# A change to a kernel

A Trainium2 kernel in raw Bass. Each change is traced through the code before it is run; then its result is given, and at the end why.

## The inputs

From the reference program:

~~~python
kernel_name = 'mk_macaron_d1_jaxref_r4_7e7b45'
_drawn_inputs = setup_inputs
def setup_inputs(seed: int=0):
    np.random.seed(seed)
    _w = jnp.asarray
    def _L0_attn_setup():
        import jax, jax.numpy as jnp
        import numpy as np
        DT = 0.01
        DAMP_MIN = 0.0005
        BATCH, SEQ, D_IN, N_STATE = (16, 512, 256, 128)
        key = jax.random.key(seed)
        k1, k2, k3, k4, k5 = jax.random.split(key, 5)
        u = jax.random.normal(k1, (BATCH, SEQ, D_IN), jnp.float32)
        A_real = jnp.minimum(jax.random.normal(k2, (N_STATE,), jnp.float32) * 0.1 - DAMP_MIN, -DAMP_MIN)
        A_imag = jax.random.normal(k3, (N_STATE,), jnp.float32)
        B = jax.random.normal(k4, (N_STATE, D_IN), jnp.float32) * 0.02
        C = jax.random.normal(k5, (D_IN, N_STATE), jnp.float32) * 0.02
        return {'u': u, 'A_real': A_real, 'A_imag': A_imag, 'B': B, 'C': C}
    _L0_attn_in = _L0_attn_setup()
    def _L0_ffn_setup():
        import jax, jax.numpy as jnp
        import numpy as np
        B, S, D, E, F = (2, 512, 256, 8, 1024)
        key = jax.random.key(seed)
        ks = jax.random.split(key, 4)
        return {'hidden_states': jax.random.normal(ks[0], (B, S, D), dtype=jnp.float32), 'Wr': jax.random.normal(ks[1], (D, E), dtype=jnp.float32) * (1.0 / np.sqrt(D)), 'W1': jax.random.normal(ks[2], (E, D, F), dtype=jnp.float32) * (1.0 / np.sqrt(D)), 'b1': jnp.zeros((E, F), dtype=jnp.float32), 'W2': jax.random.normal(ks[3], (E, F, D), dtype=jnp.float32) * (1.0 / np.sqrt(F)), 'b2': jnp.zeros((E, D), dtype=jnp.float32)}
    _L0_ffn_in = _L0_ffn_setup()
    _d = {'L0_attn_u': _L0_attn_in['u'], 'L0_attn_A_real': _L0_attn_in['A_real'], 'L0_attn_A_imag': _L0_attn_in['A_imag'], 'L0_attn_B': _L0_attn_in['B'], 'L0_attn_C': _L0_attn_in['C'], 'L0_ffn_Wr': _L0_ffn_in['Wr'], 'L0_ffn_W1': _L0_ffn_in['W1'], 'L0_ffn_b1': _L0_ffn_in['b1'], 'L0_ffn_W2': _L0_ffn_in['W2'], 'L0_ffn_b2': _L0_ffn_in['b2']}
    _x0 = _d['L0_attn_u']
    _d['L0_attn_u'] = jax.random.normal(jax.random.fold_in(jax.random.key(seed), 1), (1, 4096, 256), dtype=_x0.dtype)
    del _x0
    return _d
def setup_inputs(seed=0):
    import zlib
    import numpy as np
    out = dict(_drawn_inputs(seed))
    spreads = {'L0_ffn_b1': (0.0, 0.279), 'L0_ffn_b2': (0.0, 0.1)}
    factors = {}
    for name, (base, spread) in spreads.items():
        noise = np.random.default_rng([zlib.crc32(name.encode()), seed]).standard_normal(out[name].shape)
        drawn = base * np.exp(spread * noise) if base else spread * noise
        out[name] = jnp.asarray(drawn.astype(out[name].dtype))
    for name, factor in factors.items():
        out[name] = (out[name] * factor).astype(out[name].dtype)
    return out
~~~

## The kernel

This version passes the check below. Parts that the changes do not touch are left out, as marked.

~~~python
from contextlib import ExitStack
import concourse.bass as bass
from concourse import mybir
F32 = mybir.dt.float32
F16 = mybir.dt.float16
BF16 = mybir.dt.bfloat16
I32 = mybir.dt.int32
U32 = mybir.dt.uint32
U8 = mybir.dt.uint8
ALU = mybir.AluOpType
ACT = mybir.ActivationFunctionType
AX = mybir.AxisListType.X
ABSMAX = bass.bass_isa.ReduceOp.absmax
P = 128
T = 4096
D = 256
DC = D // P
E = 8
F = 1024
FC = F // P
N = 128
NJ = T // P
CH = 512
CT = CH // P
NC = T // CH
NT = NJ + E - 1
LATE = 4
AHEAD = 4
XS = 5
GR = 8
RING = 6
EPS = 1e-5
DT = 0.01
BIG = 8192.0
SX = 2.0 ** 10
TOP = 2.0 ** 14
HB = float(D)
EXPONENT = 0x7F800000
TINY = 1e-30
WE = DC * F
WB = 2 * WE * 2
LAG = 4
TURNS = NT // RING
def hold(engine, held, sem, value):
    engine.wait_ge(sem, value)
    if not isinstance(value, int):
        engine.sem_inc(held, 1)
def tile(turn, k):
    turn, k = turn + k // RING, k % RING
    return turn * RING + k, k, turn
def over_tiles(engine, step):
    for k in range(RING):
        step(0, k)
    with engine.Fori(1, TURNS) as it:
        for k in range(RING):
            step(it, k)
    for k in range(NT - TURNS * RING):
        step(TURNS, k)
def chunk(turn, k):
    turn, k = turn + k // 2, k % 2
    return turn * 2 + k, k, turn
def before(q, end):
    return not isinstance(q, int) or q < end
def has(q, n):
    return not isinstance(q, int) or q >= n
class Chain:
    def __init__(self, engine, sem, held=None):
        self.engine, self.sem, self.held = engine, sem, held
        self.n = 0
        self.turns = 0
    def link(self, instruction):
        instruction.then_inc(self.sem, 1)
        self.n += 1
        hold(self.engine, self.held, self.sem, self.turns + self.n)
# ... lines 75 to 87 left out
def macaron(nc, A):
    u, out = A["L0_attn_u"][0], A["out"][0]
    x1_dram = nc.dram_tensor("x_after_ffn1", [T, D], F32, kind="Internal").ap()
    rec_dram = {ph: nc.dram_tensor(f"records_{ph}", [T, 4], F32, kind="Internal").ap() for ph in (1, 2)}
    x2_dram = nc.dram_tensor("x_after_ssm", [T, D], F32, kind="Internal").ap()
    ctx = ExitStack()
    with ctx:
        def sb(name, shape, dt=F32):
            return ctx.enter_context(nc.sbuf_tensor(name, shape, dt))
        def sem(name):
            return ctx.enter_context(nc.semaphore(name))
        ARENA = 15872
        big = sb("weights_arena", [P, 2 * E * WB + 4 * ARENA], U8)
        iota_r = sb("iota_r", [P, P])
        part = sb("part", [P, 1])
# ... lines 103 to 135 left out
        nmean = sb("nmean", [P, 2, CT])
        sorti = sb("sorti", [P, NT, 3], I32)
        eid = sb("eid", [P, NT], I32)
        woff = sb("woff", [P, NT], I32)
        def view(at, *shape, dt=F32):
            size = 1
            for s in shape:
                size *= s
            words = size // 2 if dt in (F16, BF16) else size
            assert at + words <= ARENA
            a = big[:, 2 * E * WB + 4 * at:2 * E * WB + 4 * (at + words)].bitcast(dt)
            names = "abcd"[:len(shape)]
            if len(shape) == 1:
                return a
            return a.rearrange("p (" + " ".join(names) + ") -> p " + " ".join(names),
                               **{n: s for n, s in zip(names, shape)})
        xc = [view(8192 + k * CT * D, CT, D) for k in range(2)]
        xnc = [view(10240 + k * CT * D, CT, D) for k in range(2)]
        xtc = view(12288, DC, CH)
        sval = view(8192, NJ, 2, NT, dt=BF16)
        q1 = view(9472, NJ, NT, dt=BF16)
        onerow = view(10240, NJ, P, dt=BF16)
        rt = [view(14336 + 256 * k, E * NJ) for k in range(6)]
        hb = [view(k * 1024, FC, P) for k in range(2)]
        hs = [view(2048 + k * 1024, 2, FC, P, dt=F16) for k in range(2)]
        xg = [view(4096 + k * D, D) for k in range(RING)]
        xng = [view(5632 + k * D, D) for k in range(2)]
        xts = [view(6144 + k * 256, 2, DC, P, dt=F16) for k in range(2)]
        og = [view(6656 + k * D, D) for k in range(2)]
        b2b = view(7168, E * D)
        xs = [view(k * CT * D, CT, D) for k in range(XS)]
        uns = [view(5120 + k * CT * D, CT, D) for k in range(2)]
# ... lines 168 to 183 left out
        bank = [ctx.enter_context(nc.psum_tensor(f"bank{k}", [P, 512], F32)) for k in range(8)]
# ... lines 185 to 220 left out
        S = {}
        for ph in (1, 2):
            S[ph] = {k: sem(f"{k}_{ph}") for k in (
                "diff exps onehot counts rec_ready rec_stored q1 starts pos row rowused sorted_sb b2in xn turned "
                "xt_hi xt m1 gelu h_hi hsplit m2 o_chain o").split()}
            S[ph]["gath"] = [sem(f"gath{k}_{ph}") for k in range(RING)]
            S[ph]["scat"] = [sem(f"scat{k}_{ph}") for k in range(RING)]
# ... lines 228 to 237 left out
        ENTRY = NC // 2
        def in_slot(k):
            return len(range(k, NT, RING))
        def at(q, n):
            return bass.ds(q * n, n)
        def weight_parts(e, which):
            a = big[:, bass.ds(e * (2 * WB) + which * WB, WB)].bitcast(F16)
            if which == 0:
                a = a.rearrange("p (h w) -> p h w", h=2)
            else:
                a = a.rearrange("p (f h d) -> p h f d", f=FC, h=2)
            return a[:, 0], a[:, 1]
        def pool_splits(k, which):
            return {(0, 0): 0, (1, 0): 1, (1, 1): 2}.get((k, which))
        def raw(e, which):
            a = big[:, bass.ds(e * (2 * WB) + (which + LAG) * WB, WB)].bitcast(F32)
            return a if which == 0 else a.rearrange("p (f d) -> p f d", f=FC)
        braw = view(14336, D)
# ... lines 256 to 258 left out
        NPAR = 6
        block = ctx.enter_context(nc.Block())
        @block.sync
        def _(sp):
            def load_x(turn, k):
                c, k, turn = chunk(turn, k)
                if has(c, 2):
                    sp.wait_ge(a_xn, c - 1)
                sp.dma_start(xc[k], u_chunks[bass.ds(c, 1)].squeeze(0)).then_inc(xload[k], 16)
            def load_weights(turn, k):
                e, k, turn = chunk(turn, k)
                if has(e, 2):
                    sp.wait_ge(w_max, 2 * e - 2)
                for which, W in enumerate((W1, W2)):
                    sp.dma_start(big[:, bass.ds(e * (2 * WB) + (which + LAG) * WB, WB)].bitcast(F32)
                                 .rearrange("p (c f) -> p c f", c=W.shape[2]),
                                 W[bass.ds(e, 1)].squeeze(0)).then_inc(wload[2 * k + which], 16)
            def entry(turn, k):
                c = chunk(turn, k)[0]
                if before(c, NC - 1):
                    load_weights(turn, k + 1)
                if before(c, NC - 2):
                    load_x(turn, k + 2)
# ... lines 282 to 291 left out
            def load_b2(ph):
                sp.wait_ge(S[ph]["sorted_sb"], 1)
                if ph == 1:
                    sp.wait_ge(w_lo, 3 * E // 2)
                    sp.wait_ge(w_lo_dve, E // 2)
                sp.dma_start(b2b, A["L0_ffn_b2"].rearrange("e d -> (e d)").partition_broadcast(P)) \
                    .then_inc(S[ph]["b2in"], 16)
            def store_records(ph):
                sp.wait_ge(S[ph]["rec_ready"], 1)
                sp.dma_start(rec_dram[ph].rearrange("(p j) k -> p j k", p=P), records[:]).then_inc(S[ph]["rec_stored"], 16)
# ... lines 302 to 307 left out
            for c in range(NC):
                sp.wait_ge(s_x2, c + 1)
                sp.dma_start(x2_chunks[c], xs[c % XS]).then_inc(s_store[c % XS], 16)
                new = c - 1 + XS
                if c >= 1 and new < NC:
                    sp.wait_ge(s_store[new % XS], 16 * (new // XS))
                    sp.wait_ge(s_xn3, c)
# ... lines 315 to 320 left out
        def _(pool):
# ... lines 322 to 326 left out
            def inv_std(slot, means, to, by, ready, n, done):
                hold(pool, pool_held, ready, n)
                chain.link(pool.tensor_tensor(to, ve[:, slot, :], mhalf[:], ALU.pow))
                pool.tensor_tensor(by, means, to, ALU.mult).then_inc(done, 1)
            def entry_std(turn, k):
                c, k, turn = chunk(turn, k)
                if has(c, 2):
                    hold(pool, pool_held, a_xn, c - 1)
                inv_std(k, nmean[:, k], rstd[:, at(c, CT)], shift[:, at(c, CT)], a_stats, c + 1, a_nb)
            def low_parts(turn, k):
                e, k, turn = chunk(turn, k)
                for which in range(2):
                    n = pool_splits(k, which)
                    if n is None:
                        continue
                    hi, lo = weight_parts(e, which)
                    hold(pool, pool_held, w_ws, turn * 3 + n + 1)
                    pool.tensor_tensor(lo, raw(e, which), hi, ALU.subtract).then_inc(w_lo, 1)
            def entry(turn, k):
                c = chunk(turn, k)[0]
                if before(c, NC - 1):
                    entry_std(turn, k + 1)
                hold(pool, pool_held, w_max, 2 * c + 2)
                pool.partition_all_reduce(wall2[:, k, :], wmax2[:, k, :], P, ABSMAX).then_inc(w_all, 1)
                if has(c, 1):
                    low_parts(turn, k - 1)
# ... lines 353 to 359 left out
            def ffn(ph, src, dst):
                s = S[ph]
                table = src
                hold(pool, pool_held, s["q1"], 1)
                pool.tensor_tensor(sval[:, :, 0, :], q1, tile_start[:].unsqueeze(2).to_broadcast([P, NJ, NT]), ALU.mult) \
                    .then_inc(s["starts"], 1)
                hold(pool, pool_held, s["sorted_sb"], 1)
# ... lines 367 to 372 left out
                def fetch(q):
                    k = q % RING
                    if q >= RING:
                        pool.wait_ge(s["o"], q - RING + 1 + AHEAD)
                    for to, source, index in ((xg[k], table, 0), (recf[:, k, :], rec_dram[ph], 1)):
                        if index == 1 and q == 0:
                            pool.wait_ge(s["rec_stored"], 16)
                        pool.indirect_dma_start(to, None, source, bass.IndirectOffsetOnAxis(
                            ap=sorti[:, q, index:index + 1].bitcast(U32), axis=0)).then_inc(s["gath"][k], 16)
                def scatter(q):
                    pool.wait_ge(s["o"], q + 1 + AHEAD)
                    pool.indirect_dma_start(dst, bass.IndirectOffsetOnAxis(ap=sorti[:, q, 2:3].bitcast(U32), axis=0),
                                            og[q % 2], None, bounds_check=T - 1, oob_is_err=False) \
                        .then_inc(s["scat"][q % RING], 16)
                for q in range(RING):
                    fetch(q)
                for q in range(NT):
                    scatter(q)
                    if q + RING < NT:
                        fetch(q + RING)
            ffn(1, u, x1_dram)
# ... lines 394 to 402 left out
                    pool.tensor_tensor(hr[c % 2], aa[:, 0, :], aa[:, 1, :], ALU.add).then_inc(s_hr, 1)
                if c + 2 < NC:
                    n = c + 2
                    if n >= 2:
                        hold(pool, pool_held, s_un, n - 1)
                    inv_std(n % 2, nm[:, n % 2, :], rs[:, n % 2, :], nb[:, n % 2, :], s_stats, n + 1, s_nb)
                if 0 <= c + 1 < NC:
                    hold(pool, pool_held, s_gs, c + 2)
                    if c >= 0:
                        hold(pool, pool_held, s_zi, c + 1)
                    pool.tensor_tensor(mod[:, 1, :], gs, turn[:, 1, :], ALU.mult).then_inc(s_mi, 1)
                if c >= 1:
                    d = c - 1
                    if d >= 2:
                        hold(pool, pool_held, s_xn3, d - 1)
                    inv_std(2 + d % 2, nmean[:, d % 2], rstd[:, d * CT:(d + 1) * CT], shift[:, d * CT:(d + 1) * CT],
                            s_st3, d + 1, s_nb3)
            ffn(2, x2_dram, out)
        @block.scalar
        def _(act):
            def normalise(src, dst, biases, scales, ready, n, done):
                hold(act, act_held, ready, n)
                for i in range(CT):
                    last = act.activation(dst[:, i, :], src[:, i, :], ACT.Identity, bias=biases(i), scale=scales(i))
                last.then_inc(done, 1)
            def entry_rows(turn, k):
                c, k, turn = chunk(turn, k)
                if has(c, 2):
                    hold(act, act_held, a_t, c - 1)
                normalise(xc[k], xnc[k], lambda i: shift[:, bass.ds(c * CT + i, 1)],
                          lambda i: rstd[:, bass.ds(c * CT + i, 1)], a_nb, c + 1, a_xn)
            def entry(turn, k):
                c = chunk(turn, k)[0]
                if before(c, NC - 1):
                    entry_rows(turn, k + 1)
                hold(act, act_held, a_t, c + 1)
                if has(c, 1):
                    hold(act, act_held, a_lg, c)
                for d in range(DC):
                    last = act.copy(xtc[:, d, :], bank[2 * k + d][:])
                last.then_inc(a_xt, 1)
                hold(act, act_held, w_sc, c + 1)
                for which in range(2):
                    hi, lo = weight_parts(c, which)
                    src = raw(c, which)
                    scale = wscale[:, bass.ds(c * 2 + which, 1)]
                    n = pool_splits(k, which)
                    if has(c, 2):
                        if n is None:
                            hold(act, act_held, w_lo_dve, turn)
                        else:
                            hold(act, act_held, w_lo, turn * 3 + n - 2)
                    act.activation(hi, src, ACT.Copy, scale=scale).then_inc(w_hi, 1)
                    if n is not None:
                        act.activation(src, src, ACT.Copy, scale=scale).then_inc(w_ws, 1)
            entry_rows(0, 0)
            Chain(act, None).over_chunks(entry)
            def ffn(ph):
                s = S[ph]
                act.wait_ge(s["diff"], 1)
                act.activation(rt[1], rt[0], ACT.Exp).then_inc(s["exps"], 1)
                act.activation(spare[:], mhalf[:, 0:1], ACT.Gelu)
                act.sem_inc(s["gelu"], AHEAD)
                act.wait_ge(s["sorted_sb"], 1)
                act.wait_ge(inv_done, 1)
                def norm(turn, k):
                    q, k, turn = tile(turn, k)
                    if has(q, 2):
                        act.wait_ge(s["turned"], q - 1)
                    act.wait_ge(s["gath"][k], turn * 32 + 32)
                    act.activation(xng[k % 2], xg[k], ACT.Identity, bias=recf[:, k, 0:1], scale=recf[:, k, 1:2]) \
                        .then_inc(s["xn"], 1)
                def step(turn, k):
                    ahead = (turn, k + 2)
                    q, k, turn = tile(turn, k)
                    if not isinstance(q, int) or q + 2 < NT:
                        norm(*ahead)
                    e = act.value_load(eid[0:1, at(q, 1)], min_val=0, max_val=E - 1)
                    for half in range(2):
                        act.wait_ge(s["m1"], q * 2 + half + 1)
                        if isinstance(q, int) and (q, half) == (NT - 2, 0):
                            act.sem_inc(s["xn"], 1)
                        if half == 0 and (not isinstance(q, int) or q >= 2):
                            act.wait_ge(s["hsplit"], q * 2 - 2)
                        for f in range(half * 4, half * 4 + 4):
                            src = bank[2 * (k % 2) + half][:, (f % 4) * P:(f % 4 + 1) * P]
                            last = act.activation(hb[k % 2][:, f, :], src, ACT.Gelu,
                                                  bias=b1t[:, bass.ds(e * FC + f, 1)], scale=inv1[:, bass.ds(e, 1)])
                        last.then_inc(s["gelu"], 1)
                norm(0, 0)
                norm(0, 1)
                over_tiles(act, step)
            ffn(1)
            act.activation(spare[:], mhalf[:, 0:1], ACT.Exp)
            for c in range(-2, NC + 2):
                if 0 <= c + 1 < NC:
                    act.wait_ge(s_ut, c + 2)
                    if c >= 0:
                        act.wait_ge(s_g, c + 1)
                    for d in range(DC):
                        last = act.copy(uts[:, d, :], bank[d][:])
                    last.then_inc(s_uts, 1)
                if c >= 2:
                    d3 = c - 2
                    if d3 >= 2:
                        act.wait_ge(s_t3, d3 - 1)
                    normalise(xs[d3 % XS], xn3[d3 % 2], lambda i: shift[:, d3 * CT + i:d3 * CT + i + 1],
                              lambda i: rstd[:, d3 * CT + i:d3 * CT + i + 1], s_nb3, d3 + 1, s_xn3)
                if 0 <= c + 1 < NC:
                    act.wait_ge(s_g, c + 2)
                    if c >= 0:
                        act.wait_ge(s_mi, c + 1)
                        act.wait_ge(s_in, c + 1)
                    act.copy(gs, bank[4][:]).then_inc(s_gs, 1)
                if c >= 2:
                    act.wait_ge(s_t3, d3 + 1)
                    if d3 >= 1:
                        act.wait_ge(s_lg, d3)
                    for d in range(DC):
                        last = act.copy(xt3[:, d, :], bank[2 + d][:])
                    last.then_inc(s_xt3, 1)
                for n in {-2: (0, 1), -1: ()}.get(c, (c + 2,) if c + 2 < NC else ()):
                    if n >= 2:
                        act.wait_ge(s_ut, n - 1)
                    normalise(xs[n % XS], uns[n % 2], lambda i: nb[:, n % 2, i:i + 1],
                              lambda i: rs[:, n % 2, i:i + 1], s_nb, n + 1, s_un)
            ffn(2)
        @block.vector
        def _(dve):
            chain = Chain(dve, dve_chain, dve_held)
            link = chain.link
            dve.wait_ge(iota_done, 2)
            dve.tensor_copy(iota_r[:], iota_i[:])
            link(dve.tensor_copy(part[:], part_i[:]))
            dve.tensor_scalar(ident[:], iota_r[:], part[:], None, ALU.is_equal).then_inc(const_done, 1)
            dve.tensor_scalar(earlier[:], iota_r[:], part[:], None, ALU.is_gt)
            dve.memset(ones[:], 1.0)
            dve.memset(one[:], 1.0)
            dve.tensor_scalar(rev[:], iota_r[:, 0:E], -1.0, float(E), ALU.mult, ALU.add)
            dve.tensor_scalar(tile_start[:], iota_r[:, 0:NJ], float(P), -BIG, ALU.mult, ALU.add)
            dve.tensor_copy(iota_b[:], iota_r[:])
            dve.memset(records[:, :, 3], 0.0)
            def row_stats(src, k, means, done):
                for i in range(CT):
                    last = dve.bn_stats(stats[:, k, i, :], src[:, i, :])
                link(last)
                for i in range(CT):
                    last = dve.bn_aggr(mv[:, k, i, :], stats[:, k, i, :])
                link(last)
                dve.tensor_scalar(means, mv[:, k, :, 0], -1.0, None, ALU.mult)
                dve.tensor_scalar(ve[:, k, :], mv[:, k, :, 1], EPS, None, ALU.add).then_inc(done, 1)
            def entry_stats(turn, k):
                c, k, turn = chunk(turn, k)
                dve.wait_ge(xload[k], turn * 16 + 16)
                if has(c, 2):
                    dve.wait_ge(a_nb, c - 1)
                row_stats(xc[k], k, nmean[:, k], a_stats)
            def entry_logits(turn, k):
                c, k, turn = chunk(turn, k)
                dve.wait_ge(a_lg, c + 1)
                dve.tensor_copy(logits[:, at(c, CT), :],
                                bank[6 + k][:, 0:CT * E].rearrange("p (i e) -> p i e", e=E)).then_inc(a_lgsb, 1)
            def entry(turn, k):
# ... lines 566 to 568 left out
                for which in range(2):
                    dve.wait_ge(wload[2 * k + which], turn * 16 + 16)
                    dve.tensor_reduce(wmax2[:, k, which:which + 1],
                                      big[:, bass.ds(c * (2 * WB) + (which + LAG) * WB, WB)].bitcast(F32),
                                      AX, ALU.max, apply_absolute_value=True).then_inc(w_max, 1)
                if has(c, 1):
                    entry_logits(turn, k - 1)
                if k == 1:
                    hi, lo = weight_parts(c - 1, 1)
                    dve.wait_ge(w_hi, 2 * c)
                    dve.scalar_tensor_tensor(lo, raw(c - 1, 1), wscale[:, bass.ds(c * 2 - 1, 1)], hi,
                                             ALU.mult, ALU.subtract).then_inc(w_lo_dve, 1)
                two = at(c, 2)
# ... lines 582 to 618 left out
            def double(n):
                c0, s0 = turn[:, 0, 0:n], turn[:, 1, 0:n]
                cn, sn = turn[:, 0, n - 1:n], turn[:, 1, n - 1:n]
                dve.tensor_scalar(back[:, 0, 0:n], s0, sn, None, ALU.mult)
                link(dve.tensor_scalar(back[:, 1, 0:n], c0, sn, None, ALU.mult))
                dve.scalar_tensor_tensor(turn[:, 0, n:2 * n], c0, cn, back[:, 0, 0:n], ALU.mult, ALU.subtract)
                link(dve.scalar_tensor_tensor(turn[:, 1, n:2 * n], s0, cn, back[:, 1, 0:n], ALU.mult, ALU.add))
            def readout(part):
                col_a, col_b, how = (0, 1, ALU.subtract) if part == 0 else (1, 0, ALU.add)
                tmp = aa[:, part, :]
                link(dve.tensor_scalar(tmp, turn[:, col_b, :], col(15), None, ALU.mult))
                link(dve.scalar_tensor_tensor(back[:, part, :], turn[:, col_a, :], col(14), tmp, ALU.mult, how))
            def product_scales():
                dve.wait_ge(b1_all, 1)
                w2x = lambda t, k: t[:, 0:2 * E].rearrange("p (e k) -> p k e", k=2)[:, k, :]
                link(dve.scalar_tensor_tensor(hpow[:], w2x(wall, 0), HB, b1all[:], ALU.mult, ALU.add))
                link(dve.tensor_scalar(hpow[:].bitcast(I32), hpow[:].bitcast(I32), EXPONENT, None, ALU.bitwise_and))
                link(dve.reciprocal(hscale[:], hpow[:]))
                dve.tensor_scalar(hscale[:], hscale[:], TOP, None, ALU.mult)
                dve.tensor_scalar(inv1[:], w2x(wpow, 0), 1.0 / (TOP * SX), None, ALU.mult)
                link(dve.tensor_scalar(hpow[:], hpow[:], 1.0 / TOP, None, ALU.mult))
                dve.scalar_tensor_tensor(inv2[:], w2x(wpow, 1), 1.0 / TOP, hpow[:], ALU.mult, ALU.mult) \
                    .then_inc(inv_done, 1)
            def route(ph):
# ... lines 643 to 683 left out
                link(dve.tensor_copy(posi, pos))
                sloti = pos.bitcast(I32)
                link(dve.tensor_scalar(sloti, posi, P - 1, None, ALU.bitwise_and))
                tli = first.bitcast(I32)
                link(dve.tensor_scalar(tli, posi, 7, None, ALU.arith_shift_right))
                slot_b, tile_b = rt[5][:, 192:208].bitcast(BF16), rt[5][:, 208:224].bitcast(BF16)
                dve.tensor_copy(slot_b, sloti)
                link(dve.tensor_copy(tile_b, tli))
                dve.tensor_tensor(q1, iota_b[:, 0:NT].unsqueeze(1).to_broadcast([P, NJ, NT]),
                                  tile_b.unsqueeze(2).to_broadcast([P, NJ, NT]), ALU.is_equal).then_inc(s["q1"], 1)
                dve.wait_ge(s["q1"], 1)
                dve.tensor_scalar(sval[:, :, 1, :], q1, part[:], None, ALU.mult).then_inc(s["pos"], 1)
                for g in range(NJ // GR):
                    rows = slice(GR * g, GR * g + GR)
                    dve.tensor_tensor(onerow[:, rows, :], iota_b[:].unsqueeze(1).to_broadcast([P, GR, P]),
                                      slot_b[:, rows].unsqueeze(2).to_broadcast([P, GR, P]),
                                      ALU.is_equal).then_inc(s["row"], 1)
                ntc = view(12288, NT, E)
                link(dve.tensor_tensor(ntc, iota_r[:, 0:NT].unsqueeze(2).to_broadcast([P, NT, E]),
                                       tend.unsqueeze(1).to_broadcast([P, NT, E]), ALU.is_ge))
                eidf = view(12800, NT)
                link(dve.tensor_reduce(eidf, ntc, AX, ALU.add))
                dve.tensor_scalar(eid[:], eidf, float(E - 1), None, ALU.min)
                dve.tensor_scalar(woff[:], eidf, float(E - 1), float(2 * WB), ALU.min, ALU.mult)
                dve.wait_ge(s["exps"], 1)
                link(dve.tensor_reduce(halfp, je(rt[1]), AX, ALU.add))
                link(dve.reciprocal(halfp, halfp))
                dve.tensor_scalar(halfp, halfp, 0.5, None, ALU.mult).then_inc(s["rec_ready"], 1)
                dve.wait_ge(s["rowused"], NJ // GR)
                start, place = bank[4][:, 0:NT], bank[4][:, NT:2 * NT]
                token, column = view(12928, NT), view(13056, NT)
                link(dve.tensor_copy(token, start))
                dve.tensor_scalar(column, start, BIG, 1.0 / P, ALU.add, ALU.mult)
                link(dve.tensor_tensor(token, token, place, ALU.add))
                dve.tensor_scalar(sorti[:, :, 0], token, BIG, float(T - 1), ALU.add, ALU.min)
                dve.scalar_tensor_tensor(sorti[:, :, 1], place, float(NJ), column, ALU.mult, ALU.add)
                dve.tensor_scalar(sorti[:, :, 2], token, BIG, None, ALU.add).then_inc(s["sorted_sb"], 1)
            def ffn(ph):
                s = S[ph]
                dve.sem_inc(s["o"], AHEAD)
                dve.wait_ge(s["sorted_sb"], 1)
                if ph == 1:
                    for n in (1, 2, 4, 8, 16, 32):
                        double(n)
                dve.wait_ge(s["b2in"], 16)
                def expert(q):
                    return dve.value_load(eid[0:1, at(q, 1)], min_val=0, max_val=E - 1)
                def split_x(turn, k):
                    q, k, turn = tile(turn, k)
                    dve.wait_ge(s["turned"], q + 1)
                    if has(q, 2):
                        dve.wait_ge(s["m1"], q * 2 - 2)
                    src = bank[6 + k % 2][:, 0:DC * P].rearrange("p (c t) -> p c t", c=DC)
                    dve.tensor_scalar(xts[k % 2][:, 0], src, SX, None, ALU.mult).then_inc(s["xt_hi"], 1)
                    dve.wait_ge(s["xt_hi"], q + 1)
                    dve.scalar_tensor_tensor(xts[k % 2][:, 1], src, SX, xts[k % 2][:, 0], ALU.mult, ALU.subtract) \
                        .then_inc(s["xt"], 1)
                def split_h(turn, k):
                    q, k, turn = tile(turn, k)
                    e = expert(q)
                    if has(q, 2):
                        dve.wait_ge(s["m2"], q - 1)
                    for half in range(2):
                        f = slice(4 * half, 4 * half + 4)
                        dve.wait_ge(s["gelu"], q * 2 + half + 1 + AHEAD)
                        sc = hscale[:, bass.ds(e, 1)]
                        dve.tensor_scalar(hs[k % 2][:, 0, f, :], hb[k % 2][:, f, :], sc, None, ALU.mult) \
                            .then_inc(s["h_hi"], 1)
                        dve.wait_ge(s["h_hi"], q * 2 + half + 1)
                        dve.scalar_tensor_tensor(hs[k % 2][:, 1, f, :], hb[k % 2][:, f, :], sc,
                                                 hs[k % 2][:, 0, f, :], ALU.mult, ALU.subtract).then_inc(s["hsplit"], 1)
                def result(turn, k):
                    _, before_k, before_turn = tile(turn, k - 2)
                    q, k, turn = tile(turn, k)
                    e = expert(q)
                    dve.wait_ge(s["m2"], q + 1)
                    if has(q, 2):
                        dve.wait_ge(s["scat"][before_k], before_turn * 16 + 16)
                    o, acc = og[k % 2], bank[4 + k % 2]
                    i2 = inv2[:, bass.ds(e, 1)]
                    dve.scalar_tensor_tensor(o, acc[:, D:2 * D], i2, b2b[:, bass.ds(e * D, D)], ALU.mult, ALU.add) \
                        .then_inc(s["o_chain"], 1)
                    dve.wait_ge(s["o_chain"], q * 2 + 1)
                    dve.scalar_tensor_tensor(o, acc[:, 0:D], i2, o, ALU.mult, ALU.add).then_inc(s["o_chain"], 1)
                    dve.wait_ge(s["o_chain"], q * 2 + 2)
                    dve.scalar_tensor_tensor(o, o, recf[:, k, 2:3], xg[k], ALU.mult, ALU.add).then_inc(s["o"], 1)
                def step(turn, k):
                    q = tile(turn, k)[0]
                    if not isinstance(q, int) or q + 2 < NT:
                        split_x(turn, k + 2)
                    if not isinstance(q, int) or q + 1 < NT:
                        split_h(turn, k + 1)
                    result(turn, k)
                split_x(0, 0)
                split_x(0, 1)
                split_h(0, 0)
                over_tiles(dve, step)
            route(1)
            ffn(1)
            for n in (64, 128, 256):
                double(n)
            link(dve.memset(state[:], 0.0))
            for c in range(-2, NC + LATE):
                if c >= LATE:
                    b = c - LATE
                    dve.wait_ge(s_lg, b + 1)
                    dve.tensor_copy(logits[:, b * CT:(b + 1) * CT, :],
                                    bank[5][:, 0:CT * E].rearrange("p (i e) -> p i e", e=E)).then_inc(s_lgsb, 1)
                if c == 0:
                    readout(0)
                    readout(1)
                if 0 <= c < NC:
                    dve.wait_ge(s_gs, c + 1)
                    dve.tensor_tensor(mod[:, 0, :], gs, turn[:, 0, :], ALU.mult).then_inc(s_in, 1)
                    dve.wait_ge(s_in, c + 1)
                    if c >= 1:
                        dve.wait_ge(s_aa, c)
                    dve.tensor_tensor_scan(zz[:, 0, :], rho[:].to_broadcast([P, CH]), mod[:, 0, :], state[:, 0:1],
                                           ALU.mult, ALU.add).then_inc(s_zr, 1)
                    dve.wait_ge(s_mi, c + 1)
                    dve.tensor_tensor_scan(zz[:, 1, :], rho[:].to_broadcast([P, CH]), mod[:, 1, :],
                                           state[:, 1:2], ALU.mult, ALU.add).then_inc(s_zi, 1)
                    dve.wait_ge(s_zr, c + 1)
                    dve.wait_ge(s_zi, c + 1)
                    zr, zi = zz[:, 0, CH - 1:CH], zz[:, 1, CH - 1:CH]
                    cl, sl = turn[:, 0, CH - 1:CH], turn[:, 1, CH - 1:CH]
                    dve.tensor_tensor(ev[:, 20:21], zi, sl, ALU.mult)
                    link(dve.tensor_tensor(ev[:, 21:22], zr, sl, ALU.mult))
                    dve.scalar_tensor_tensor(state[:, 0:1], zr, cl, ev[:, 20:21], ALU.mult, ALU.add)
                    dve.scalar_tensor_tensor(state[:, 1:2], zi, cl, ev[:, 21:22], ALU.mult, ALU.subtract)
                if c + 2 < NC:
                    n = c + 2
                    dve.wait_ge(sx[n % XS], 16 * (n // XS) + 16)
                    if n >= 2:
                        dve.wait_ge(s_nb, n - 1)
                    row_stats(xs[n % XS], n % 2, nm[:, n % 2, :], s_stats)
                if 1 <= c <= NC:
                    b = c - 1
                    dve.wait_ge(s_y, b + 1)
                    for h in range(2):
                        rows = xs[b % XS][:, 2 * h:2 * h + 2, :]
                        last = dve.tensor_tensor(rows, rows, bank[6 + h][:].rearrange("p (i d) -> p i d", d=D), ALU.add)
                    last.then_inc(s_x2, 1)
                    dve.wait_ge(s_x2, b + 1)
                    if b >= 2:
                        dve.wait_ge(s_nb3, b - 1)
                    row_stats(xs[b % XS], 2 + b % 2, nmean[:, b % 2], s_st3)
            dve.wait_ge(s_lgsb, NC)
            route(2)
            ffn(2)
        @block.tensor
        def _(pe):
            pe.wait_ge(const_done, 1)
            pe.wait_ge(par_in, 16 * NPAR)
            for c in range(DC):
                pe.transpose(bank[4][:, c * N:(c + 1) * N], braw[:, c * P:(c + 1) * P], ident[:])
                pe.transpose(bank[4][:, DC * N + c * P:DC * N + (c + 1) * P], craw[:, c, :], ident[:])
            pe.transpose(bank[5][:, 0:E * FC], b1raw, ident[0:E * FC, 0:E * FC]).then_inc(par_t, 1)
            def turn_rows(src, banks, done):
                for d in range(DC):
                    for i in range(CT):
                        last = pe.transpose(banks[d][:, i * P:(i + 1) * P], src[:, i, d * P:(d + 1) * P], ident[:])
                last.then_inc(done, 1)
            def route_logits(src, dst, done):
                for i in range(CT):
                    for d in range(DC):
                        last = pe.matmul(dst[:, i * E:(i + 1) * E], src[:, d, i * P:(i + 1) * P], wr[:, d, :],
                                         start=(d == 0), stop=(d == DC - 1))
                last.then_inc(done, 1)
            def entry(turn, k):
                c = chunk(turn, k)[0]
                pe.wait_ge(a_xn, c + 1)
                if has(c, 2):
                    pe.wait_ge(a_xt, c - 1)
                turn_rows(xnc[k], bank[2 * k:2 * k + 2], a_t)
                pe.wait_ge(a_xt, c + 1)
                if has(c, 2):
                    pe.wait_ge(a_lgsb, c - 1)
                route_logits(xtc, bank[6 + k][:, 0:CT * E], a_lg)
            Chain(pe, None).over_chunks(entry)
            def route(ph):
                s = S[ph]
                onehot = rt[3][:, 0:E * NJ // 2].bitcast(BF16)
                pe.wait_ge(s["onehot"], 1)
                pe.matmul(bank[5][:, 0:256], earlier[:], onehot, start=True, stop=True)
                pe.matmul(bank[5][:, 256:512], ones[:], onehot, start=True, stop=True).then_inc(s["counts"], 1)
                pe.wait_ge(s["pos"], 1)
                pe.wait_ge(s["starts"], 1)
                for g in range(NJ // GR):
                    pe.wait_ge(s["row"], g + 1)
                    for i in range(GR):
                        j = GR * g + i
                        last = pe.matmul(bank[4][:, 0:2 * NT], onerow[:, j, :], sval[:, j, :, :].rearrange("p a b -> p (a b)"),
                                         start=(j == 0), stop=(j == NJ - 1))
                    last.then_inc(s["rowused"], 1)
                pe.wait_ge(s["sorted_sb"], 1)
            def ffn(ph):
                s = S[ph]
                def turn_tile(q, k):
                    pe.wait_ge(s["xn"], q + 1)
                    if has(q, 2):
                        pe.wait_ge(s["xt"], q - 1)
                    for d in range(DC):
                        last = pe.transpose(bank[6 + k][:, d * P:(d + 1) * P], xng[k][:, d * P:(d + 1) * P],
                                            ident[:])
                    last.then_inc(s["turned"], 1)
                def weights_of(q):
                    return pe.value_load(woff[0:1, at(q, 1)], min_val=0, max_val=(E - 1) * 2 * WB)
                def product1(q, k, w):
                    pe.wait_ge(s["xt"], q + 1)
                    for half in range(2):
                        acc = bank[2 * (k) + half]
                        pe.wait_ge(s["gelu"], q * 2 - 3 + half + AHEAD)
                        for f in range(4 * half, 4 * half + 4):
                            weights = [big[:, bass.ds(w + 2 * (wpart * WE + d * F + f * P), 2 * P)].bitcast(F16)
                                       for wpart in range(2) for d in range(DC)]
                            for block_of in weights:
                                pe.lower_ap(block_of, for_matmul_weights=True)
                            n = 0
                            for wpart in range(2):
                                for d in range(DC):
                                    for xpart in range(2 - wpart):
                                        last = pe.matmul(acc[:, (f % 4) * P:(f % 4 + 1) * P], weights[wpart * DC + d],
                                                         xts[k][:, xpart, d, :], start=(n == 0), stop=(n == 5))
                                        n += 1
                        last.then_inc(s["m1"], 1)
                def product2(q, k, w):
                    acc = bank[4 + k][:, 0:D]
                    pe.wait_ge(s["o"], q - 1 + AHEAD)
                    for f in range(FC):
                        if f % 4 == 0:
                            pe.wait_ge(s["hsplit"], q * 2 + f // 4 + 1)
                            parts = [[big[:, bass.ds(w + (WB + 4 * g * D), 2 * n * D)].bitcast(F16) for n in (2, 1)]
                                     for g in range(f, f + 4)]
                            for both, high in parts:
                                pe.lower_ap(both)
                                pe.lower_ap(high)
                        both, high = parts[f % 4]
                        pe.matmul(bank[4 + k][:], hs[k][:, 0, f, :], both, start=(f == 0), stop=False)
                        last = pe.matmul(acc, hs[k][:, 1, f, :], high, start=False, stop=(f == FC - 1))
                    last.then_inc(s["m2"], 1)
                turn_tile(0, 0)
                turn_tile(1, 1)
                product1(0, 0, weights_of(0))
                with pe.Fori(0, NT // 2) as it:
                    q = it * 2
                    w = [weights_of(q + n) for n in range(3)]
                    for k in range(2):
                        turn_tile(q + k + 2, k)
                        product1(q + k + 1, 1 - k, w[k + 1])
                        product2(q + k, k, w[k])
                product2(NT - 1, (NT - 1) % 2, weights_of(NT - 1))
            route(1)
            ffn(1)
            for c in range(-1, NC + 3):
                if 1 <= c <= NC:
                    b = c - 1
                    pe.wait_ge(s_hr, b + 1)
                    if b >= 1:
                        pe.wait_ge(s_x2, b)
                    for i in range(CT):
                        last = pe.matmul(bank[6 + i // 2][:, (i % 2) * D:(i % 2 + 1) * D],
                                         hr[b % 2][:, i * P:(i + 1) * P], ct[:], start=True, stop=True)
                    last.then_inc(s_y, 1)
                if c + 1 < NC:
                    n = c + 1
                    pe.wait_ge(s_un, n + 1)
                    if n >= 1:
                        pe.wait_ge(s_uts, n)
                    turn_rows(uns[n % 2], bank[0:2], s_ut)
                if c >= 3:
                    b = c - 3
                    pe.wait_ge(s_xt3, b + 1)
                    if b >= 1:
                        pe.wait_ge(s_lgsb, b)
                    route_logits(xt3, bank[5][:, 0:CT * E], s_lg)
                if c + 1 < NC:
                    pe.wait_ge(s_uts, n + 1)
                    if n >= 1:
                        pe.wait_ge(s_gs, n)
                    for d in range(DC):
                        last = pe.matmul(bank[4][:], bt[:, d, :], uts[:, d, :], start=(d == 0), stop=(d == DC - 1))
                    last.then_inc(s_g, 1)
                if 2 <= c < NC + 2:
                    b = c - 2
                    pe.wait_ge(s_xn3, b + 1)
                    if b >= 1:
                        pe.wait_ge(s_xt3, b)
                    turn_rows(xn3[b % 2], bank[2:4], s_t3)
            route(2)
            ffn(2)
INPUTS = ("L0_attn_u L0_attn_A_real L0_attn_A_imag L0_attn_B L0_attn_C L0_ffn_Wr L0_ffn_W1 L0_ffn_b1 L0_ffn_W2 "
          "L0_ffn_b2").split()
def kernel(**inputs):
    import concourse.bacc as bacc
    import numpy as np
    from concourse.bass_utils import run_bass_kernel_spmd
    nc = bacc.Bacc("TRN2", target_bir_lowering=False, num_devices=1)
    arrays = {name: np.ascontiguousarray(inputs[name]) for name in INPUTS}
    aps = {name: nc.dram_tensor(name, a.shape, F32, kind="ExternalInput").ap() for name, a in arrays.items()}
    aps["out"] = nc.dram_tensor("out", (1, T, D), F32, kind="ExternalOutput").ap()
    macaron(nc, aps)
    return run_bass_kernel_spmd(nc, [arrays], core_ids=[0]).results[0]["out"]
~~~

## The check

Each version is built for the chip and then run in the instruction-level simulator with its race detector on. The run must end, and the outputs must be finite and agree with the reference within bounds. A version can fail by a data race, a semaphore race, a deadlock, NaN or inf, wrong values, a read of memory that it has not written, or a refusal by the build. The simulator fills memory that was never written with NaN and refuses most reads of bytes that still belong to an earlier tile.

## Change 1, to the kernel above

~~~diff
--- before.py
+++ after.py
@@ -480,7 +480,7 @@
                     e = act.value_load(eid[0:1, at(q, 1)], min_val=0, max_val=E - 1)
                     for half in range(2):
                         act.wait_ge(s["m1"], q * 2 + half + 1)
-                        if isinstance(q, int) and (q, half) == (NT - 2, 0):
+                        if isinstance(q, int) and (q, half) == (NT - 1, 0):
                             act.sem_inc(s["xn"], 1)
                         if half == 0 and (not isinstance(q, int) or q >= 2):
                             act.wait_ge(s["hsplit"], q * 2 - 2)
@@ -761,11 +761,9 @@
                         dve.wait_ge(s["scat"][before_k], before_turn * 16 + 16)
                     o, acc = og[k % 2], bank[4 + k % 2]
                     i2 = inv2[:, bass.ds(e, 1)]
-                    dve.scalar_tensor_tensor(o, acc[:, D:2 * D], i2, b2b[:, bass.ds(e * D, D)], ALU.mult, ALU.add) \
+                    dve.scalar_tensor_tensor(o, acc[:, 0:D], i2, b2b[:, bass.ds(e * D, D)], ALU.mult, ALU.add) \
                         .then_inc(s["o_chain"], 1)
-                    dve.wait_ge(s["o_chain"], q * 2 + 1)
-                    dve.scalar_tensor_tensor(o, acc[:, 0:D], i2, o, ALU.mult, ALU.add).then_inc(s["o_chain"], 1)
-                    dve.wait_ge(s["o_chain"], q * 2 + 2)
+                    dve.wait_ge(s["o_chain"], q + 1)
                     dve.scalar_tensor_tensor(o, o, recf[:, k, 2:3], xg[k], ALU.mult, ALU.add).then_inc(s["o"], 1)
                 def step(turn, k):
                     q = tile(turn, k)[0]
@@ -913,13 +911,13 @@
                     for f in range(FC):
                         if f % 4 == 0:
                             pe.wait_ge(s["hsplit"], q * 2 + f // 4 + 1)
-                            parts = [[big[:, bass.ds(w + (WB + 4 * g * D), 2 * n * D)].bitcast(F16) for n in (2, 1)]
-                                     for g in range(f, f + 4)]
-                            for both, high in parts:
-                                pe.lower_ap(both)
-                                pe.lower_ap(high)
-                        both, high = parts[f % 4]
-                        pe.matmul(bank[4 + k][:], hs[k][:, 0, f, :], both, start=(f == 0), stop=False)
+                            parts = [big[:, bass.ds(w + (WB + (2 * g + h) * 2 * D), 2 * D)].bitcast(F16)
+                                     for g in range(f, f + 4) for h in range(2)]
+                            for block_of in parts:
+                                pe.lower_ap(block_of)
+                        high, low = parts[2 * (f % 4)], parts[2 * (f % 4) + 1]
+                        pe.matmul(acc, hs[k][:, 0, f, :], high, start=(f == 0), stop=False)
+                        pe.matmul(acc, hs[k][:, 0, f, :], low, start=False, stop=False)
                         last = pe.matmul(acc, hs[k][:, 1, f, :], high, start=False, stop=(f == FC - 1))
                     last.then_inc(s["m2"], 1)
                 turn_tile(0, 0)
@@ -929,8 +927,8 @@
                     q = it * 2
                     w = [weights_of(q + n) for n in range(3)]
                     for k in range(2):
+                        product1(q + k + 1, 1 - k, w[k + 1])
                         turn_tile(q + k + 2, k)
-                        product1(q + k + 1, 1 - k, w[k + 1])
                         product2(q + k, k, w[k])
                 product2(NT - 1, (NT - 1) % 2, weights_of(NT - 1))
             route(1)
~~~

### Trace

1. Hunks, in the diff's order.
 - ACT `step`: the extra `act.sem_inc(s["xn"], 1)` moves from tile `NT - 2`, half 0, to tile `NT - 1`, half 0. Semaphores `xn`, `m1`.
 - DVE `result`: three instructions become two. Only `acc[:, 0:D]` of bank 4/5 is read, and `o_chain` rises once per tile with wait `q + 1`. Buffers `og`, `b2b`, `xg`.
 - PE `product2`: the 512-column matmul becomes two 256-column ones into `acc`, with new slices of `big`.
 - PE loop: `product1(q + k + 1, ...)` now precedes `turn_tile(q + k + 2, k)`. Banks 0-3, 6, 7; semaphores `xn`, `xt`, `turned`, `m1`.

2. Constants: NT = 32 + 8 - 1 = 39, RING = 6, TURNS = 6. `over_tiles` ends with `step(6, 0..2)`, that is q = 36, 37, 38 as Python ints. The test `(q, half) == (38, 0)` therefore fires exactly once per phase. The PE loop runs q = 0, 2, ..., 36, so its last `turn_tile` is tile 39, a dummy that waits `xn >= 40`. `norm` gives 39 increments and the `sem_inc` gives the fortieth. The total is right.

3. Can the moved `sem_inc` satisfy a different wait, making a semaphore race on `xn`? `turn_tile(38)` waits `xn >= 39`, and that must be met by `norm(38)`. The `sem_inc` follows `act.wait_ge(s["m1"], 77)`, and m1 reaches 77 only in `product1(38)`, first half. That product comes after `turn_tile(38)` in the PE stream (last trip: product1(37), turn_tile(38), product2(36), product1(38), turn_tile(39), product2(37)). It also waits `xt >= 39`, which needs `turned >= 39`. The wait for 39 has thus been passed before the extra increment. At the old place (m1 >= 75) it would precede `turn_tile(38)` under the new order, so the two edits belong together.

4. Does the last trip deadlock? `turn_tile(39)` blocks until ACT reaches q = 38. ACT at q = 37 has no `norm`, needs m1 of 75 and 76 (product1(37), done) and `hsplit >= 72`, which is `split_h(35)`. DVE runs that in step 34, needing `m2 >= 34`, long past. At q = 38, m1 >= 77 comes from product1(38), already issued, and the `sem_inc` stands before the `hsplit >= 74` wait. product1(38) needs gelu 77 and 78: 4 initial plus 73 and 74 halves, i.e. tile 36's two halves. Those need ACT's step 36 and `hsplit >= 70`. No cycle.

5. First and middle trips. After turn_tile(0), turn_tile(1), product1(0): product1(1) waits `xt >= 2`, given by `split_x(0, 1)` before the DVE loop, and gelu 3 and 4, met by AHEAD. Then turn_tile(2) waits `xn >= 3` (norm(2), at the start of ACT step 0, needs `turned >= 1`) and `xt >= 1`. DVE step 0 needs `turned >= 3`, then `split_h(1)` and `m2 >= 1`. product2(0) needs hsplit 1 and 2 from `split_h(0, 0)`, before the loop.
 In a middle trip, q = 20, k = 0: product1(21) needs `xt >= 22` (DVE step 19) and gelu 43 and 44, which is 39 and 40 halves, tile 19. turn_tile(22) needs `xn >= 23`, from ACT step 20, whose `norm(22)` needs `turned >= 21`. product2(20) needs `split_h(20)`, DVE step 19, behind `split_x(21)` with `turned >= 22`, given in the previous trip. It flows.

6. Are the shared buffers still protected under the swap? `xts[k]`: `split_x(22)` waits m1 >= 42, so product1(20) is done. Bank 6: turn_tile(22) waits `xt >= 21`, so split_x(20) has finished reading it. `xng[0]`: norm(22) waits `turned >= 21`. Banks 0-3 keep their gelu wait. Each depends on a count that the swap leaves unchanged.

7. The dummy tile reads `xng[1]`, words 5888 to 6143 of the arena, and `uns[0]` spans 5120 to 6143. Formerly turn_tile(39) preceded product1(38), so ACT's m1 wait ordered its later `normalise(xs[0], uns[0])` after that read. Now m1 = 78 precedes the read. Is another path present? ACT waits `s_nb >= 1`; Pool's `inv_std` raises it after `s_stats >= 1`; DVE raises that in `row_stats` after `ffn(1)`, whose `result(38)` waits `m2 >= 39`. product2(38) follows turn_tile(39) on PE, and the Trainium skill's tensor engine page states that matmuls, transposes being such, start and complete in program order. The read is therefore ordered before the write through PE, DVE, Pool, ACT.

8. Other users of that span and of bank 7 after phase 1: `xs` occupies 0 to 5119, clear of it. Bank 7 is next written by PE itself and read by DVE after `s_y`. The dummy's write to bank 7 waits `xt >= 38`, so split_x(37) has read. Some view lines and the SSM load lines are left out; the printed writers there all follow PE or DVE work.

9. Weight slices. `weight_parts(e, 1)` lays out `"p (f h d) -> p h f d"`, so block (f, h) starts at element (2f + h)·256, byte (2f + h)·512. The new `WB + (2 * g + h) * 2 * D` gives the same, with length 512 bytes = 256 fp16. For g = 7, h = 1 the end is 15·512 + 512 = 8192 = WB (2·2048·2). In bounds. `parts[2 * (f % 4)]` is the high part and the next the low. The list is rebuilt at f = 0 and f = 4. Addresses per group go from four distinct to eight; the Trainium skill does not say how many registers there are, and nothing printed shows a shortage.

10. Accumulation. At f = 0 the first matmul has `start=True`, clears the bank's bits and writes columns 0-255; the second adds over exactly those columns, the third likewise, through f = 7 with `stop` on the last. The PSUM page says a matmul without the first flag adds where the bit is set. One group is open in the bank. The sum hi·hi + hi·lo + lo·hi equals the former `acc[:, 0:D] + acc[:, D:2D]`, which both used the factor `i2`; columns 256-511 now go unread, so nothing stale enters. Rounding differs only at fp32 level.

11. DVE `result`. After tile q, `o_chain` stands at q + 1, matching the wait, so the read of `o` follows its write. The removed wait of 2q + 2 guarded the removed instruction. One PSUM tensor input only. Bank 4/5 reuse waits `o >= q - 1 + AHEAD`, raised by the last instruction of result(q - 2), itself behind `o_chain`. `og` keeps its `scat` wait. No printed line elsewhere waits on `o_chain`.

12. Weighing: counts, layout, accumulation and liveness hold. The riskiest new access is turn_tile(39)'s late read of `xng[1]` against `uns[0]`, closed by `dve.wait_ge(s["m2"], q + 1)` in `result` and the chain s_stats, s_nb. What remains open is address-register pressure and unprinted lines. The forecast is that the version passes.

Verdict before the run: it passes the check (chance of passing: 88 in 100).

### Result

The version passed the check. It also gave the right result on a Trainium2 chip.

## Why change 1 passed

A near version failed with a semaphore race:

~~~text
SemaphoreRace: PE (I-8033) waits for semaphore $155 xn_1 >= 39, which can be met by Activation (I-2707) (incremented it to 39) and also by Activation (I-2790) (incremented it to 40): on hardware the wait may pass after either.
~~~

From that version to this one:

~~~diff
--- before.py
+++ after.py
@@ -481,5 +481,5 @@
                     for half in range(2):
                         act.wait_ge(s["m1"], q * 2 + half + 1)
-                        if isinstance(q, int) and (q, half) == (NT - 2, 0):
+                        if isinstance(q, int) and (q, half) == (NT - 1, 0):
                             act.sem_inc(s["xn"], 1)
                         if half == 0 and (not isinstance(q, int) or q >= 2):
~~~

The place most easily broken is the dummy `turn_tile(39)`. PE waits there for `xn >= 40`, but `norm` gives only 39 increments, so `act.sem_inc(s["xn"], 1)` supplies the fortieth. `turn_tile(38)` waits `xn >= 39`, and this must be met by `norm(38)` alone.

The swap makes the PE's last trip product1(37), turn_tile(38), product2(36), product1(38), turn_tile(39), product2(37). With the test at `(NT - 2, 0)`, ACT needs only m1 >= 75, raised by product1(37), which now stands before turn_tile(38). Nothing then holds the extra increment until PE has passed its wait for 39, or until the increment of `norm(38)` has landed. The near version's message reports this: `xn_1 >= 39` can be met by the increment to 39 and also by the one to 40. The instruction ids are likely `norm(38)` and the `sem_inc`.

With `(NT - 1, 0)`, ACT first passes m1 >= 77, raised in product1(38), behind turn_tile(38) on PE. The original kernel was safe at `NT - 2` because turn_tile(38) preceded product1(37).

The rule comes from the message: a wait must not be satisfiable by an increment that may land before the one it is meant for. No deadlock follows, since m1 = 77 does not depend on turn_tile(39). The narrower `product2` also holds: its sum stays in one group over `acc`, and `o_chain` counts one per tile.

The trace in hindsight. The forecast was right, and by the right cause. Step 3 decided it: it traced m1 >= 77 to product1(38), behind `turn_tile(38)`, and foresaw that the old place, m1 >= 75, would come too early under the new order. The near version's run confirms that.

The gelu counts 77 and 78, the arena words 5888 to 6143, the block end 8192 and the fortieth `xn` increment all hold.

Step 7 partly rests on Pool and load lines left out, and step 9 left register pressure open. The pass settles that the build accepts the eight lowered addresses and that the late `xng[1]` read raises no reported race; the chip run gave the right result.

To carry over. When a change swaps two steps on one engine, recheck any extra `sem_inc` on another engine that was timed by one of them: it must still be ordered after every earlier wait on that semaphore that it could otherwise satisfy, or after the increments that such a wait counts.
